# A change to a kernel

A Trainium2 kernel in raw Bass. Each change is traced through the code before it is run; then its result is given, and at the end why.

## The inputs

The reference program's inputs, by name, type and shape:

~~~text
x: float32 [32, 112, 512]
ctx_2048: float32 [32, 375, 512]
mask_BxS2_ik0: int32 [32, 375]
L0_attn_qkv: float32 [512, 1536]
L0_attn_o_proj: float32 [512, 512]
L0_attn_gamma: float32 [512]
L0_attn_beta: float32 [512]
L0_xattn_Wq: float32 [512, 512]
L0_xattn_bq: float32 [512]
L0_xattn_Wk: float32 [512, 512]
L0_xattn_bk: float32 [512]
L0_xattn_Wv: float32 [512, 512]
L0_xattn_bv: float32 [512]
L0_xattn_Wo: float32 [512, 512]
L0_xattn_bo: float32 [512]
L0_xattn_ln_gamma: float32 [512]
L0_xattn_ln_beta: float32 [512]
L0_xattn_residual_scale: float32 []
L0_ffn_w1: float32 [2048, 512]
L0_ffn_b1: float32 [2048]
L0_ffn_w2: float32 [512, 2048]
L0_ffn_b2: float32 [512]
~~~

## The kernel

This version passes the check below. Parts that the changes do not touch are left out, as marked.

~~~python
from contextlib import ExitStack
import concourse.bass as bass
from concourse import mybir
F32 = mybir.dt.float32
F32R = mybir.dt.float32r
BF16 = mybir.dt.bfloat16
I32 = mybir.dt.int32
ALU = mybir.AluOpType
ACT = mybir.ActivationFunctionType
AX_X = mybir.AxisListType.X
AX_XY = mybir.AxisListType.XY
B, S, D = 32, 112, 512
T = 375
TP = 376
P = 128
C = D // P
GB = 4
NG = B // GB
GT = GB * S
# ... lines 20 to 28 left out
ROUND = 12582912.0
# ... lines 30 to 37 left out
def wait(eng, sem, value):
    if isinstance(value, int) and value <= 0:
        return
    eng.wait_ge(sem, value)
def steps(eng, body, n, lead):
    for k in range(lead):
        body(k, k % 2, k // 2)
    with eng.Fori(lead // 2, (n - 2) // 2) as i:
# ... lines 46 to 49 left out
def span(start, n):
    return slice(start, start + n) if isinstance(start, int) else bass.ds(start, n)
class Names:
    def __init__(self, nc, ctx, tag):
        self.nc, self.ctx, self.tag = nc, ctx, tag
    def sb(self, name, shape, dt=F32):
        return self.ctx.enter_context(self.nc.sbuf_tensor(f"{self.tag}_{name}", shape, dt))
    def banks(self, name, n, dt=F32, width=512):
        return [self.ctx.enter_context(self.nc.psum_tensor(f"{self.tag}_{name}{i}", [P, width], dt)) for i in range(n)]
    def sem(self, name):
        if self.tag == "sa":
            LEFT.setdefault("counts", []).append(self.nc.alloc_semaphore(name=f"{self.tag}_{name}"))
            return LEFT["counts"][-1]
        return self.ctx.enter_context(self.nc.semaphore(f"{self.tag}_{name}"))
def row(ap, n=S):
    return ap.rearrange("(a d) -> a d", a=1).broadcast_to([n, ap.shape[0]])
def self_attention(nc, x, wqT, wkT, wvT, wo, gamma, beta, xwq, xbq, w1, w2, xw, ctxT, tokens, wraw, wA, wZ, wQ, w1q, w2q, sw1, sw2, x1_d, q_d):
    stays = ExitStack()
    s = Names(nc, stays, "left")
    xn = [s.sb(f"xn{i}", [P, C, GT], F32R) for i in range(2)]
    qraw, qb = s.sb("qraw", [P, C, D]), s.sb("qb", [P, 5, C, S])
    x1_out, q_out = s.sem("x1_out"), s.sem("q_out")
    LEFT.update(w2q=w2q, stays=stays, cx=[t[:, :, 0:TP] for t in xn], wo=(qraw, xw[2]), x1_out=x1_out, q_out=q_out, qb=qb)
    with ExitStack() as ctx:
        n = Names(nc, ctx, "sa")
        ident = n.sb("ident", [P, P])
        causal = n.sb("causal", [S, GB, S])
        half = n.sb("half", [P, GB])
# ... lines 78 to 87 left out
        xnT = n.sb("xnT", [P, C, GT])
        gT = n.sb("gT", [P, C, GT])
        qa = n.sb("qa", [P, 3, C, S])
        sc = n.sb("sc", [S, GB, S])
        pr = n.sb("pr", [S, GB, S])
        pT = n.sb("pT", [S, GB, S])
        nmax, rsum, rinv = n.sb("nmax", [S, GB]), n.sb("rsum", [S, GB]), n.sb("rinv", [S, GB])
        nbias = n.sb("nbias", [S, GB])
        st, mv, ve, rstd = (n.sb("st", [S, GB, 6]), n.sb("mv", [S, GB, 2]), n.sb("ve", [S, GB]), n.sb("rstd", [S, GB]))
        st1, mv1, ve1, rstd1 = (n.sb("st1", [P, GB, 6]), n.sb("mv1", [P, GB, 2]), n.sb("ve1", [P, GB]), n.sb("rstd1", [P, GB]))
# ... lines 98 to 121 left out
        x_v = x.rearrange("(g b) s d -> g s b d", b=GB)
# ... lines 123 to 125 left out
        LAST = NG - 1
# ... lines 127 to 132 left out
        def pieces(g):
            lo = g * GT % D
            n0 = min(GT, D - lo)
            return [(0, n0, lo)] + ([(n0, GT - n0, 0)] if n0 < GT else [])
        def batches(g):
            return slice(g // 2 * 8, g // 2 * 8 + 3) if g % 2 == 0 else slice(g // 2 * 8 + 3, g // 2 * 8 + 8)
        @block.sync
        def _(sp):
            for c in range(C):
                for k, w in enumerate((wqT, wkT)):
                    sp.dma_start(raw[k][:, c, :], w[:, c, :]).then_inc(w_in[c], 16)
            sp.dma_start(xh[0], x_v[0]).then_inc(x0_in, 16)
            for k, w in enumerate((wvT, wo)):
# ... lines 146 to 161 left out
            for g in range(NG):
                if g + 2 < NG:
                    sp.wait_ge(u_int, g + 2)
                    unit(g + 2)
                elif g + 2 == NG:
                    sp.wait_ge(u_int, NG)
# ... lines 168 to 185 left out
                if g + 2 < NG:
# ... lines 187 to 191 left out
            sp.wait_ge(x1_ok, tile0(NG))
            sp.dma_start(x1_t[:, tile0(LAST):tile0(NG), :], own[1][:, 0:tiles(LAST), :]).then_inc(x1_out, 16)
            for h in range(2):
                sp.wait_ge(q_ok, 4 * LAST + 2 * h + 2)
                half_q = slice(h * 2 * S, (h + 1) * 2 * S)
                sp.dma_start(q_v[:, batches(LAST), half_q], q_s[1][:, :, half_q]).then_inc(q_out, 16)
        @block.gpsimd
        def _(pool):
# ... lines 200 to 205 left out
            nc.gpsimd.affine_select(out=causal[:], in_=causal[:], compare_op=ALU.is_ge, fill=-3.0e38, base=0,
                                    pattern=[[0, GB], [-1, S]], channel_multiplier=1).then_inc(const_ok, 1)
            def norm(g):
                pool.wait_ge(ve_ok, g + 1)
                nc.gpsimd.tensor_tensor(rstd[:], ve[:], half[0:S, 0:GB], ALU.pow).then_inc(rstd_ok, 1)
# ... lines 211 to 214 left out
            for g in range(NG):
# ... lines 216 to 223 left out
        def _(act):
            def product_high(k):
                act.wait_ge(prod_done, k + 1)
                w = wA if k < 4 else wZ
                nc.scalar.copy(w[0][:, k % 4, :], bG[k][:, 0:D]).then_inc(prod_hi, 1)
            def queries(g, chunks=range(C)):
                for c in chunks:
# ... lines 231 to 234 left out
                    if g % 2 == 0:
                        nc.scalar.activation(qa[:, :, c, :], by_batch(bank[:, 0:3 * S]), ACT.Identity, bias=bq[:, c:c + 1])
                        end = nc.scalar.activation(qb[:, 0, c, 0:columns(g) - 3 * S], bank[:, 3 * S:columns(g)], ACT.Identity, bias=bq[:, c:c + 1])
                    else:
                        nc.scalar.activation(qb[:, 0, c, S - columns(g) + GT:S], bank[:, 0:columns(g) - GT], ACT.Identity, bias=bq[:, c:c + 1])
                        end = nc.scalar.activation(qb[:, 1:5, c, :], by_batch(bank[:, columns(g) - GT:columns(g)]), ACT.Identity, bias=bq[:, c:c + 1])
                    end.then_inc(q_ok, 1)
            def x1_high(g):
                for c in range(C):
# ... lines 244 to 246 left out
                    nc.scalar.copy(x1T[0][:, c, 0:columns(g)], bX[c][:, 0:columns(g)]).then_inc(x1hi_ok, 1)
            def unit(g, f):
                if g % 2 == 0:
                    act.wait_ge(u_turn, 2 * g + f + 1)
                    nc.scalar.copy(w1q[:, f, g // 2 * D:(g // 2 + 1) * D], bW[:, 0:D]).then_inc(u_ok, 1)
            def turned(g):
                for c in range(C):
# ... lines 254 to 257 left out
                    nc.scalar.activation(xnT[:, c, :], bX[c][:, 0:GT], ACT.Identity,
                                         bias=bet[:, c:c + 1], scale=gam[:, c:c + 1]).then_inc(xnT_ok, 1)
            def mixed(g):
                for c in range(C):
                    act.wait_ge(ut_done, 4 * g + c + 1)
                    nc.scalar.activation(gT[:, c, :], bX[c][:, 0:GT], ACT.Identity,
                                         bias=bet[:, c:c + 1], scale=gam[:, c:c + 1]).then_inc(u32_ok, 1)
                    for at, size, to in pieces(g):
                        high = nc.scalar.activation(u[0][:, c, to:to + size], bX[c][:, at:at + size], ACT.Identity,
                                                    bias=bet[:, c:c + 1], scale=gam[:, c:c + 1])
                    high.then_inc(uhi_ok, 1)
            def body(g):
                for c in range(C):
                    act.wait_ge(g_done, 4 * g + c + 1)
                    wait(act, ulo_ok, 4 * (g - 1) + c + 1)
                    nc.scalar.copy(gT[:, c, :], bM[c % 2][:, 0:GT]).then_inc(g_ok, 1)
# ... lines 274 to 281 left out
                for j in range(GB):
                    nc.scalar.activation(pr[:, j, :], sc[:, j, :], ACT.Exp, bias=nbias[:, j:j + 1], scale=ASCALE,
# ... lines 284 to 290 left out
                nc.scalar.copy(pT[:, :, :].rearrange("p b s -> p (b s)"), bP[0:S, 0:GT]).then_inc(pt_ok, 1)
# ... lines 292 to 304 left out
            for g in range(NG):
# ... lines 306 to 309 left out
            act.wait_ge(g_done, 4 * NG)
            nc.scalar.copy(xn[0][:, :, 0:TP], wraw[:, :, 0:TP]).then_inc(chi_ok, 1)
# ... lines 312 to 315 left out
        def _(dve):
# ... lines 317 to 321 left out
            def statistics(g):
# ... lines 323 to 326 left out
                for j in range(GB):
# ... lines 328 to 330 left out
                for j in range(GB):
                    nc.vector.bn_aggr(mv[:, j, :], st[:, j, :]).then_inc(stat, 1)
                dve.wait_ge(stat, 8 * g + 8)
                nc.vector.tensor_scalar(ve[:], mv[:, :, 1], EPS, None, ALU.add).then_inc(ve_ok, 1)
            def normalise(g):
                dve.wait_ge(rstd_ok, g + 1)
                for j in range(GB):
                    nc.vector.tensor_scalar(xh[g % 2][:, j, :], xh[g % 2][:, j, :], mv[:, j, 0:1], rstd[:, j:j + 1],
                                            ALU.subtract, ALU.mult).then_inc(xhat_ok, 1)
            def results(g):
                dve.wait_ge(r_in[g % 2], 16 * (g // 2 + 1))
                for k in range(tiles(g)):
# ... lines 343 to 345 left out
                    nc.vector.scalar_tensor_tensor(out=tile, in0=bM[k % 2][:, 0:D], scalar=0.5, in1=tile,
                                                   op0=ALU.mult, op1=ALU.add).then_inc(res_ok, 1)
                    dve.wait_ge(res_ok, i + 1)
                    nc.vector.bn_stats(st1[:, k, :], tile).then_inc(stat1, 1)
            def x1_moments(g):
# ... lines 351 to 355 left out
                nc.vector.tensor_scalar(ve1[:, 0:tiles(g)], mv1[:, 0:tiles(g), 1], EPS / 4, None, ALU.add).then_inc(ve1_ok, 1)
            def x1_norm(g):
                dve.wait_ge(rstd1_ok, g + 1)
                for k in range(tiles(g)):
                    tile = own[g % 2][:, k, :]
                    nc.vector.tensor_scalar(tile, tile, mv1[:, k, 0:1], rstd1[:, k:k + 1], ALU.subtract, ALU.mult).then_inc(x1_ok, 1)
# ... lines 362 to 374 left out
            def unit(g):
                par, pair = g % 2, g // 2
                nch = C if par == 0 else 1
                scale = sw1[:, pair * C:pair * C + C] if par == 0 else sw2[:, pair:pair + 1]
# ... lines 379 to 382 left out
                nc.vector.tensor_scalar(wstep[:, 0:nch], wmax[:, 0:nch], 1.0 / QMAX, QEPS, ALU.mult, ALU.max).then_inc(u_step, 1)
                dve.wait_ge(u_step, 3 * g + 2)
                nc.vector.tensor_copy(scale, wstep[:, 0:nch])
                nc.vector.reciprocal(winv[:, 0:nch], wstep[:, 0:nch]).then_inc(u_step, 1)
                dve.wait_ge(u_step, 3 * g + 3)
                for c in range(C):
                    k = c if par == 0 else 0
                    nc.vector.tensor_scalar(wraw[:, c, :], wraw[:, c, :], winv[:, k:k + 1], ROUND, ALU.mult,
                                            ALU.add).then_inc(u_round, 1)
                dve.wait_ge(u_round, 4 * g + 4)
                if par == 0:
                    wait(dve, u_turn, 4 * pair)
                    nc.vector.tensor_scalar(wint[:], flat, -ROUND, None, ALU.add).then_inc(u_int, 1)
                else:
                    nc.vector.tensor_scalar(w2q[:, :, pair * P:(pair + 1) * P], flat.rearrange("p (m i) -> p m i", m=M), -ROUND, None,
                                            ALU.add).then_inc(u_int, 1)
# ... lines 399 to 411 left out
            def body(g):
# ... lines 413 to 418 left out
                else:
                    dve.wait_ge(g_done, 4 * NG)
# ... lines 421 to 425 left out
                nc.vector.tensor_tensor(sc[:].rearrange("p b s -> p (b s)"), bS[0:S, 0:GT],
                                        causal[:].rearrange("p b s -> p (b s)"), ALU.add).then_inc(sc_ok, 1)
# ... lines 428 to 430 left out
                nc.vector.tensor_scalar(nbias[:], nmax[:], -ASCALE, None, ALU.mult).then_inc(nb_ok, 1)
# ... lines 432 to 436 left out
                for j in range(GB):
                    nc.vector.tensor_scalar(pr[:, j, :], pr[:, j, :], rinv[:, j:j + 1], None, ALU.mult).then_inc(pn_ok, 1)
# ... lines 439 to 460 left out
            for g in range(NG):
# ... lines 462 to 472 left out
        def _(pe):
            def product(out, lhs, rhs, done, late=None):
                order = [(c, k) for c in range(C) for k in range(3)] if late is None else [(c, k) for k in range(3) for c in range(C)]
                for i, (c, k) in enumerate(order):
# ... lines 477 to 479 left out
                    mm = nc.tensor.matmul(out, lhs(l, c), rhs(r, c), start=i == 0, stop=i == len(order) - 1)
# ... lines 481 to 535 left out
            def turned(g):
                pe.wait_ge(xhat_ok, 4 * g + 4)
                for c in range(C):
# ... lines 539 to 544 left out
                    for j in range(GB):
                        mm = nc.tensor.transpose(bX[c][:, j * S:(j + 1) * S], xh[g % 2][:, j, c * P:(c + 1) * P], ident[0:S, 0:S])
                    mm.then_inc(tx_done, 1)
            def mixed(g):
                pe.wait_ge(pt_ok, g + 1)
                for c in range(C):
# ... lines 551 to 554 left out
                    for j in range(GB):
                        mm = nc.tensor.matmul(bX[c][:, j * S:(j + 1) * S], xh[g % 2][:, j, c * P:(c + 1) * P], pT[:, j, :], start=True, stop=True)
                    mm.then_inc(ut_done, 1)
            def body(g):
                pe.wait_ge(xlo_ok, 4 * g + 4)
                for c in range(C):
# ... lines 561 to 570 left out
                    product(bM[c % 2][:, 0:GT], lambda l, k: wA[l][:, k, c * P:(c + 1) * P],
# ... lines 572 to 578 left out
                for j in range(GB):
# ... lines 580 to 597 left out
                for j in range(GB):
# ... lines 599 to 621 left out
            for g in range(NG):
# ... lines 623 to 629 left out
def cross_attention(nc, ctxT, maskT, craw, w, bk, bv, bo, ln_gamma, ln_beta, rscale, x1_d, q_d, x2_d, x2_first, amax):
    later = ExitStack()
    x2_out = [later.enter_context(nc.semaphore(f"left_x2_out{p}")) for p in range(2)]
    LEFT.update(later=later, x2_out=x2_out)
    with ExitStack() as ctx:
# ... lines 635 to 696 left out
        def _(sp):
# ... lines 698 to 710 left out
            sp.wait_ge(x1_out, 16 * NG)
            sp.dma_start(wraw_o[:], xwo).then_inc(wo_in, 16)
            sp.wait_ge(q_out, 16 * (NG + 1))
            def body(b, par, pair):
# ... lines 715 to 724 left out
                if isinstance(b, int) and b == B - 2:
                    sp.dma_start(x2_first[:], x2_d[0:GB].rearrange("b s d -> s b d")).then_inc(first_in, 16)
# ... lines 727 to 731 left out
        def _(pool):
# ... lines 733 to 739 left out
            def x1_beta(t):
# ... lines 741 to 743 left out
                nc.gpsimd.tensor_tensor(x1[t % 2][:], x1[t % 2][:], bet[:], ALU.add).then_inc(x1b_ok, 1)
# ... lines 745 to 750 left out
            def body(b, par, pair):
                tail = tile_of(b - 1)
                for h in range(C):
                    if h == 3 and tail is not None and not last(b):
                        norm2(tail)
                    if not (last(b) and h >= 2):
                        pool.wait_ge(pr_ok, 12 * b + 3 * h + 3)
                        wait(pool, ps_ok, 4 * b + h)
                        nc.gpsimd.tensor_tensor(psum01[:], third(h, 0), third(h, 1), ALU.add).then_inc(p01_ok, 1)
                        pool.wait_ge(p01_ok, 4 * b + h + 1)
                        wait(pool, sum_done, 4 * b + h - 1)
                        nc.gpsimd.tensor_tensor(psum[h % 2][:], psum01[:], third(h, 2), ALU.add).then_inc(ps_ok, 1)
# ... lines 763 to 772 left out
        def _(act):
            def split_high(b, par):
# ... lines 775 to 777 left out
                nc.scalar.copy(cx[par][0], craw).then_inc(chi_ok, 1)
            act.wait_ge(bk_in, 16 * NFIRST)
            def keys(b, m):
                act.wait_ge(k_done, 4 * b + m + 1)
                nc.scalar.activation(kf[:, m, :], bKV[0][:, 0:TP], ACT.Identity, bias=bkt[:, m:m + 1]).then_inc(k_ok, 1)
            def values(b, par, t):
# ... lines 784 to 786 left out
                nc.scalar.copy(v[par][:, t, :], bKV[1][0:TW, 0:D]).then_inc(v_ok, 1)
# ... lines 788 to 791 left out
            def body(b, par, pair):
                for h in range(C):
# ... lines 794 to 797 left out
                    nc.scalar.activation(pr[h][:], bSC[0:TW, :, 0:TC * S], ACT.Exp, scale=XSCALE).then_inc(exp_ok, 1)
# ... lines 799 to 809 left out
            for i, ints, bank in w2_blocks:
                act.wait_ge(w2_turn, i + 1)
                nc.scalar.copy(ints, bank.rearrange("p (m o) -> p m o", m=M2)).then_inc(w2_ok, 1)
        @block.vector
        def _(dve):
# ... lines 815 to 820 left out
            nc.vector.tensor_scalar(keep[:], keep[:], 0.5, E50, ALU.is_gt, ALU.mult).then_inc(top_ok, 1)
# ... lines 822 to 825 left out
            nc.vector.tensor_tensor(rs2[:], rs[:], rs[:], ALU.mult).then_inc(top_ok, 1)
# ... lines 827 to 832 left out
            def attended(b, h):
# ... lines 834 to 838 left out
                nc.vector.tensor_tensor(at[:], bank[:, 0:S], rinv[:], ALU.mult).then_inc(at_ok, 1)
# ... lines 840 to 842 left out
                for lo, size, to in pieces(b):
                    hi = nc.vector.tensor_scalar(cT[0][:, h, to:to + size], at[:, lo:lo + size], bvt[:, h:h + 1], None, ALU.add)
                hi.then_inc(cthi_ok, 1)
                dve.wait_ge(cthi_ok, s + 1)
                for lo, size, to in pieces(b):
                    low = nc.vector.scalar_tensor_tensor(out=cT[1][:, h, to:to + size], in0=at[:, lo:lo + size], scalar=bvt[:, h:h + 1],
                                                         in1=cT[0][:, h, to:to + size].bitcast(F32), op0=ALU.add, op1=ALU.subtract)
                low.then_inc(ctlo_ok, 1)
            def tail1(t, mv=mv, st=st):
                if t == 0:
                    dve.wait_ge(small_in, 16 * NSMALL)
                    dve.wait_ge(q_out, 16 * (NG + 1))
                dve.wait_ge(o_done, t + 1)
                nc.vector.tensor_tensor(dl, bKV[1][:, 0:D], bot[:], ALU.add).then_inc(dl_ok, 1)
# ... lines 857 to 862 left out
                nc.vector.tensor_scalar(ve[:], mv[:, 1:2], rs2[:, 0:1], EPS, ALU.mult, ALU.add).then_inc(ve_ok, 1)
                nc.vector.scalar_tensor_tensor(out=dl, in0=dl, scalar=mv[:, 0:1], in1=gam[:], op0=ALU.subtract,
                                               op1=ALU.mult).then_inc(y_ok, 1)
            def tail2(t):
                dve.wait_ge(rstd_ok, t + 1)
                nc.vector.tensor_tensor(rr[:], rstd[:], rs[:], ALU.mult).then_inc(rr_ok, 1)
# ... lines 869 to 871 left out
                nc.vector.scalar_tensor_tensor(out=x1[t % 2][:], in0=dl, scalar=rr[:, 0:1], in1=x1[t % 2][:], op0=ALU.mult,
                                               op1=ALU.add).then_inc(y2_ok, 1)
# ... lines 874 to 879 left out
                nc.vector.tensor_scalar(ve2[:], mv[:, 1:2], EPS, None, ALU.add).then_inc(ve2_ok, 1)
            def tail3(t):
                dve.wait_ge(rstd2_ok, t + 1)
                nc.vector.tensor_scalar(x1[t % 2][:], x1[t % 2][:], mv[:, 0:1], rstd2[:, 0:1], ALU.subtract, ALU.mult).then_inc(x2_ok, 1)
# ... lines 884 to 929 left out
        def _(pe):
            def keys(b, par, m):
                wait(pe, k_ok, 4 * b + m)
                for c in range(C):
                    for k, (l, r) in enumerate(PASSES):
# ... lines 935 to 937 left out
            def values(b, par, t):
# ... lines 939 to 942 left out
                for c in range(C):
                    for k, (l, r) in enumerate(PASSES):
# ... lines 945 to 947 left out
            def output(b, chunks=range(C)):
                t = tile_of(b)
                own = slice(t % CR * P, t % CR * P + P)
# ... lines 951 to 957 left out
                for c in chunks:
                    if last(b):
                        pe.wait_ge(ctlo_ok, 4 * b + c + 1)
                    for k, (l, r) in enumerate(PASSES):
# ... lines 962 to 996 left out
            def body(b, par, pair):
                for h in range(C):
# ... lines 999 to 1003 left out
                    for t in range(TC):
                        for j in range(NJ):
                            own = slice(j * HD, (j + 1) * HD)
# ... lines 1007 to 1028 left out
                    if h >= 2 and not last(b):
                        values(b + 1, 1 - par, h - 2)
            every(body)
            attend(B - 1, 1, C - 2)
            sums(B - 1, C - 2)
            output(B - 1, range(0, 2))
            attend(B - 1, 1, C - 1)
            sums(B - 1, C - 1)
            output(B - 1, range(2, C))
            pe.wait_ge(const_ok, 4)
            pe.wait_ge(exp_ok, C * B)
            for i, ints, bank in w2_blocks:
                wait(pe, w2_ok, i - NJ + 1)
                for m in range(M2):
                    mm = nc.tensor.transpose(bank[:, m * P:(m + 1) * P], ints[:, m, :], identb[:])
                mm.then_inc(w2_turn, 1)
    LEFT["stays"].close()
def ffn(nc, w1q, w2q, sw1, sw2, b1, b2, x2_d, x2_first, amax, h_d, out):
    with ExitStack() as ctx:
        n = Names(nc, ctx, "ff")
        HALF = RES * GT
        hr = n.sb("hr", [P, M, HALF])
        Q4, M2 = M // 4, M // 2
        hs = n.sb("hs", [P, 2, Q4 * GT])
        TU = UT * P
        NU = B * S // TU
        NUH = HALF // TU
        acc = [w1q[:, p, :].bitcast(F32).rearrange("p (j d) -> p j d", j=UT) for p in range(3)]
        MA = 10
        PIECES = ((0, 1), (1, 2), (2, 4), (4, 8), (8, 12), (12, 16))
        ident, identf, ones = n.sb("ident", [P, P], BF16), n.sb("identf", [P, P]), n.sb("ones", [P, P])
        xt1 = n.sb("xt1", [P, GB, D])
        xt = [x2_first, xt1[0:S]]
        xr = [xt1[:, UT * p:UT * p + UT, :] for p in range(2)]
        xqs = n.sb("xqs", [P, GB * D], BF16)
        xq = xqs[0:S].rearrange("s (b d) -> s b d", b=GB)
        xqT = [n.sb(f"xqT{p}", [P, C, GT], BF16) for p in range(2)]
        hq = n.sb("hq", [P, 2, M, TU], BF16)
        W = Q4 * GT
        hqf = hq[:].rearrange("p u m t -> p (u m t)")
        ring = [hqf[:, 0:2 * W].bitcast(F32), hqf[:, 2 * W:4 * W].bitcast(F32), hs[:, 0, :], hs[:, 1, :]]
        b1t, b2t, s2 = n.sb("b1", [P, M]), n.sb("b2", [P, D]), n.sb("s2", [P, D])
        diag = s2[:].rearrange("p (c q) -> p c q", c=C)
        s1x = n.sb("s1x", [P, M])
        xm = n.sb("xm", [P, 4])
        spread = n.sb("spread", [P, P])
        hm, hx = n.sb("hm", [P, NG * 4 + 2]), n.sb("hx", [P, 4])
        warm = n.sb("warm", [P, 1])
        magic, minus, half = n.sb("magic", [P, 1]), n.sb("minus", [P, 1]), n.sb("half", [P, GB])
        both = xqs[:].bitcast(F32)
        y = [both[:, 0:D], both[:, D:2 * D]]
        st, mv, ve, rstd = n.sb("st", [P, UT, 6]), n.sb("mv", [P, UT, 2]), n.sb("ve", [P, UT]), n.sb("rstd", [P, 3, UT])
        nmean, shift = n.sb("nmean", [P, UT]), n.sb("shift", [P, 3, UT])
        bF = n.banks("bF", 8)
        turn = [bF[4 + k][:].bitcast(BF16) for k in range(C)]
        small_in, b2_in, x_in = n.sem("small_in"), n.sem("b2_in"), [n.sem(f"x_in{p}") for p in range(2)]
        zero_ok, const_ok = n.sem("zero_ok"), n.sem("const_ok")
# ... lines 1086 to 1094 stand in the diff
        q_used, x2_in = n.sem("q_used"), [n.sem(f"x2_in{p}") for p in range(2)]
        y_ok, y2_ok, st_ok, mv_ok, ve_ok, rstd_ok, o_ok, o_out = (n.sem("y_ok"), n.sem("y2_ok"), n.sem("st_ok"), n.sem("mv_ok"),
                                                                   n.sem("ve_ok"), n.sem("rstd_ok"), n.sem("o_ok"), [n.sem(f"o_out{p}") for p in range(3)])
        x2b_ok, pow_ok, o_last = n.sem("x2b_ok"), n.sem("pow_ok"), n.sem("o_last")
        block = ctx.enter_context(nc.Block())
        x_v = x2_d.rearrange("(g b) s d -> g s b d", b=GB)
        xr_v = x2_d.rearrange("b s d -> (b s) d").rearrange("(u j p) d -> u p j d", j=UT, p=P)
        out_v = out.rearrange("b s d -> (b s) d").rearrange("(u j p) d -> u p j d", j=UT, p=P)
        h_v = h_d.rearrange("g k p w -> (g k p w)").rearrange("(p m t) -> p m t", p=P, m=M)
        def last(g):
            return isinstance(g, int) and g == NG - 1
        def round_tokens(eng, on, g, par):
            wait(eng, x_in[par], 8 * (g - par) + (16 if par else 0))
            for j in range(GB):
# ... lines 1109 to 1115 stand in the diff
            return hr[:, lo:hi, i * TU:(i + 1) * TU]
        def narrowed(eng, u):
            eng.wait_ge(hq_ok[0], u + len(PIECES))
            wait(eng, hq_ok[1], u)
        def groups(eng, body, start, stop):
            for g in range(start, min(start + 2, stop)):
                body(g, g % 2)
            if stop - start > 4:
                with eng.Fori(start // 2 + 1, stop // 2) as g:
                    body(g * 2, 0)
                    body(g * 2 + 1, 1)
            else:
                for g in range(start + 2, stop):
                    body(g, g % 2)
# ... lines 1130 to 1138 stand in the diff
                sp.dma_start(xt[par][:], x_v[g]).then_inc(x_in[par], 16)
            def spill(g, par):
                for k in range(4):
                    sp.wait_ge(h_ok, M * g + Q4 * (k + 1))
                    sp.dma_start(h_v[:, Q4 * k:Q4 * (k + 1), (g - RES) * GT:(g - RES + 1) * GT],
                                 ring[k].rearrange("p (m t) -> p m t", m=Q4)).then_inc(h_out[k], 16)
                    if k == 0 and g + 2 < NG:
                        load_x(g + 2, par)
            load_x(1, 1)
            sp.dma_start(b1t[:], b1).then_inc(small_in, 16)
            sp.dma_start(b2t[:], row(b2, P)).then_inc(b2_in, 16)
            for g in range(2, RES + 2):
                load_x(g, g % 2)
# ... lines 1152 to 1158 stand in the diff
            def hidden_back(i):
                u, k = divmod(i, 4)
                if k == 0:
                    narrowed(sp, u)
                own = (slice(None), slice(Q4 * k, Q4 * (k + 1)), slice(u * TU, (u + 1) * TU))
                sp.dma_start(hr[own], h_v[own]).then_inc(h_in[u], 16)
            sent = 0
            for u in range(NU):
                wait(sp, y2_ok, UT * (u - 1))
                sp.dma_start(xr[u % 2], xr_v[u]).then_inc(x2_in[u % 2], 16)
                if u >= 3:
                    results(u - 3)
                while sent < min(4 * NUH, (5 * u + 6) // 2):
                    hidden_back(sent)
                    sent += 1
            results(NU - 3)
            results(NU - 2)
            for j in range(UT):
                sp.wait_ge(o_last, j + 1)
                sp.dma_start(out_v[NU - 1][:, j], acc[(NU - 1) % 3][:, j]).then_inc(o_out[(NU - 1) % 3], 16)
            for p in range(3):
                sp.wait_ge(o_out[p], 16 * len(range(p, NU, 3)) + (16 * (UT - 1) if p == (NU - 1) % 3 else 0))
        @block.gpsimd
        def _(pool):
            for i, t in enumerate((identf, ident)):
                nc.gpsimd.memset(t[:], 0.0).then_inc(zero_ok, 1)
                pool.wait_ge(zero_ok, i + 1)
                nc.gpsimd.affine_select(out=t[:], in_=t[:], compare_op=ALU.not_equal, fill=1.0, base=0,
                                        pattern=[[-1, P]], channel_multiplier=1).then_inc(const_ok, 1)
                if i == 0:
                    nc.gpsimd.memset(magic[:], ROUND).then_inc(const_ok, 1)
                    nc.gpsimd.memset(minus[:], -ROUND).then_inc(const_ok, 1)
            nc.gpsimd.memset(ones[:], 1.0).then_inc(const_ok, 1)
# ... lines 1192 to 1198 stand in the diff
                pool.wait_ge(x2_in[u % 2], 16 * (u // 2) + 16)
                for j in range(UT):
                    nc.gpsimd.tensor_tensor(xr[u % 2][:, j, :], xr[u % 2][:, j, :], b2t[:], ALU.add).then_inc(x2b_ok, 1)
            def norm(u):
                pool.wait_ge(ve_ok, u + 1)
                wait(pool, o_ok, UT * (u - 2))
                nc.gpsimd.tensor_scalar(nmean[:], mv[:, :, 0], -1.0, None, ALU.mult).then_inc(pow_ok, 1)
                nc.gpsimd.tensor_tensor(rstd[:, u % 3, :], ve[:], half[:, 0:UT], ALU.pow).then_inc(pow_ok, 1)
                pool.wait_ge(pow_ok, 2 * u + 2)
                nc.gpsimd.tensor_tensor(shift[:, u % 3, :], nmean[:], rstd[:, u % 3, :], ALU.mult).then_inc(rstd_ok, 1)
            def norm_last(u, j):
                pool.wait_ge(ve_ok, u + j + 1)
                if j == 0:
                    pool.wait_ge(o_ok, UT * (u - 2))
                nc.gpsimd.tensor_tensor(rstd[:, u % 3, j:j + 1], ve[:, j:j + 1], half[:, 0:1], ALU.pow).then_inc(rstd_ok, 1)
            pool.wait_ge(b2_in, 16)
            biased(0)
            for u in range(NU):
                if u < NU - 1:
                    biased(u + 1)
                    norm(u)
                else:
                    for j in range(UT):
                        norm_last(u, j)
        @block.scalar
        def _(act):
# ... lines 1225 to 1237 stand in the diff
                act.wait_ge(LEFT["x2_out"][p], 8 * (B * S // P))
            def hidden(g, par, where):
                for k in range(4):
                    for m in range(Q4):
                        i = k * Q4 + m
                        act.wait_ge(h_done, M * g + i + 1)
                        if m == 0 and where is None:
                            wait(act, h_out[k], 16 * (g - RES))
                            wait(act, hm_ok, 4 * (g - 1) + k + 1 if g > RES else 0)
                        dst = hr[:, i, span(g * GT, GT)] if where else ring[k][:, m * GT:(m + 1) * GT]
                        nc.scalar.activation(dst, bF[i % 4][:, 0:GT], ACT.Gelu, bias=b1t[:, i:i + 1],
                                             scale=s1x[:, i:i + 1]).then_inc(h_ok, 1)
            groups(act, lambda g, par: hidden(g, par, True), 0, RES)
            groups(act, lambda g, par: hidden(g, par, None), RES, NG)
            def normalised(u):
                act.wait_ge(rstd_ok, u + 1)
                for j in range(UT):
                    nc.scalar.activation(acc[u % 3][:, j, :], acc[u % 3][:, j, :], ACT.Identity, bias=shift[:, u % 3, j:j + 1],
                                         scale=rstd[:, u % 3, j:j + 1]).then_inc(o_ok, 1)
            act.wait_ge(row_done, 1)
            nc.scalar.copy(s2[:], bF[0][:, 0:D]).then_inc(row_ok, 1)
            act.wait_ge(hsc_ok, 2)
            for lo, hi in PIECES:
                h = hidden_part(0, lo, hi)
                nc.scalar.activation(h, h, ACT.Identity, bias=magic[:, 0:1], scale=hx[:, 3:4]).then_inc(hrnd_ok, 1)
            for k in range(2):
                act.wait_ge(h_out[k], 16 * (NG - RES))
            for u in range(1, NU):
                if u >= NUH:
                    act.wait_ge(h_in[u - NUH], 16 * 4)
                for lo, hi in ((0, MA), (MA, M)):
                    h = hidden_part(u, lo, hi)
                    nc.scalar.activation(h, h, ACT.Identity, bias=magic[:, 0:1], scale=hx[:, 3:4]).then_inc(hrnd_ok, 1)
                act.wait_ge(hrnd_ok, len(PIECES) + 2 * u)
                wait(act, q_used, 2 * (u - 2) + 2)
                nc.scalar.activation(hq[:, u % 2, MA:M, :], hidden_part(u, MA, M), ACT.Identity, bias=minus[:, 0:1]).then_inc(hq_ok[1], 1)
                if u >= 3:
                    normalised(u - 3)
            normalised(NU - 3)
            normalised(NU - 2)
        @block.vector
        def _(dve):
            nc.vector.tensor_reduce(xm[0:S, 0:1], amax[:], AX_X, ALU.max).then_inc(xm_ok, 1)
            dve.wait_ge(xm_ok, 1)
            nc.vector.tensor_copy(spread[0:S, :], xm[0:S, 0:1].broadcast_to([S, P])).then_inc(xsp_ok, 1)
            dve.wait_ge(xt_all, 1)
            nc.vector.tensor_reduce(xm[:, 1:2], bF[0][:, 0:S], AX_X, ALU.max).then_inc(xm_ok, 1)
            dve.wait_ge(xm_ok, 2)
            nc.vector.tensor_scalar(xm[:, 2:3], xm[:, 1:2], 1.0 / QMAX, QEPS, ALU.mult, ALU.max).then_inc(xs_ok, 1)
            dve.wait_ge(xs_ok, 1)
            nc.vector.reciprocal(xm[:, 3:4], xm[:, 2:3]).then_inc(xs_ok, 1)
            dve.wait_ge(xs_ok, 2)
            def absmax(g, par, where):
                for k in range(4):
                    if where:
                        dve.wait_ge(h_ok, M * g + Q4 * (k + 1))
                        nc.vector.tensor_reduce(hm[:, span(4 * g + k, 1)], hr[:, Q4 * k:Q4 * (k + 1), span(g * GT, GT)],
                                                AX_XY, ALU.max, apply_absolute_value=True).then_inc(hm_ok, 1)
                    src = ring[k]
                    ends = () if where else (2, 3, 4) if last(g) and k == 3 else (Q4,)
                    for i, (lo, hi) in enumerate(zip((0,) + ends, ends)):
                        dve.wait_ge(h_ok, M * g + Q4 * k + hi)
                        nc.vector.tensor_reduce(hm[:, span(4 * g + k + i, 1)], src[:, lo * GT:hi * GT], AX_X,
                                                ALU.max, apply_absolute_value=True).then_inc(hm_ok, 1)
                    if k == 1 and not last(g):
                        tokens(g + 1, 1 - par)
            def tokens(g, par):
                wait(dve, h_done, M * (g - 1))
# ... lines 1306 to 1320 stand in the diff
            groups(dve, lambda g, par: absmax(g, par, True), 0, RES)
            groups(dve, lambda g, par: absmax(g, par, None), RES, NG)
            dve.wait_ge(hm_ok, 4 * NG + 2)
            nc.vector.tensor_reduce(hx[:, 0:1], hm[:], AX_X, ALU.max).then_inc(xm_ok, 1)
            dve.wait_ge(xm_ok, 3)
            nc.vector.tensor_copy(spread[:], hx[:, 0:1].broadcast_to([P, P])).then_inc(hsp_ok, 1)
            dve.wait_ge(ht_all, 1)
            nc.vector.tensor_reduce(hx[:, 1:2], bF[1][:, 0:P], AX_X, ALU.max).then_inc(hall_ok, 1)
            dve.wait_ge(hall_ok, 1)
            nc.vector.tensor_scalar(hx[:, 2:3], hx[:, 1:2], 1.0 / QMAX, QEPS, ALU.mult, ALU.max).then_inc(hsc_ok, 1)
            dve.wait_ge(hsc_ok, 1)
            nc.vector.reciprocal(hx[:, 3:4], hx[:, 2:3]).then_inc(hsc_ok, 1)
            for k in range(2):
                dve.wait_ge(h_out[k], 16 * (NG - RES))
            def narrow(u):
                if u == 0:
                    for i, (lo, hi) in enumerate(PIECES):
                        dve.wait_ge(hrnd_ok, i + 1)
                        nc.vector.tensor_scalar(hq[:, 0, lo:hi, :], hidden_part(0, lo, hi), -ROUND, None,
                                                ALU.add).then_inc(hq_ok[0], 1)
                    return
                dve.wait_ge(hrnd_ok, len(PIECES) + 2 * u - 1)
                wait(dve, q_used, 2 * (u - 2) + 2)
                nc.vector.tensor_scalar(hq[:, u % 2, 0:MA, :], hidden_part(u, 0, MA), -ROUND, None, ALU.add).then_inc(hq_ok[0], 1)
            def residual(u, j):
                i = UT * u + j
                dve.wait_ge(q_used, i + 1)
                wait(dve, y2_ok, i - 1)
                nc.vector.tensor_tensor(y[j], bF[i % 8][:, 0:D], s2[:], ALU.mult).then_inc(y_ok, 1)
                dve.wait_ge(x2b_ok, i + 1)
                dve.wait_ge(y_ok, i + 1)
                wait(dve, o_out[u % 3], 16 * (u // 3))
                nc.vector.tensor_tensor(acc[u % 3][:, j, :], y[j], xr[u % 2][:, j, :], ALU.add).then_inc(y2_ok, 1)
                dve.wait_ge(y2_ok, i + 1)
                nc.vector.bn_stats(st[:, j, :], acc[u % 3][:, j, :]).then_inc(st_ok, 1)
            def statistics(u, lo, hi):
                dve.wait_ge(st_ok, UT * u + hi)
                wait(dve, rstd_ok, u)
                for j in range(lo, hi):
                    nc.vector.bn_aggr(mv[:, j, :], st[:, j, :]).then_inc(mv_ok, 1)
                dve.wait_ge(mv_ok, UT * u + hi)
                nc.vector.tensor_scalar(ve[:, lo:hi], mv[:, lo:hi, 1], EPS, None, ALU.add).then_inc(ve_ok, 1)
            narrow(0)
            dve.wait_ge(row_ok, 1)
            nc.vector.tensor_scalar(s2[:], s2[:], hx[:, 2:3], None, ALU.mult).then_inc(hsc_ok, 1)
            narrow(1)
            dve.wait_ge(hsc_ok, 3)
            for u in range(NU - 1):
                residual(u, 0)
                residual(u, 1)
                statistics(u, 0, UT)
                if u + 2 < NU:
                    narrow(u + 2)
            for j in range(UT):
                residual(NU - 1, j)
                statistics(NU - 1, j, j + 1)
            for j in range(UT):
                dve.wait_ge(rstd_ok, NU + j)
                nc.vector.tensor_scalar(acc[(NU - 1) % 3][:, j, :], acc[(NU - 1) % 3][:, j, :], mv[:, j, 0:1], rstd[:, (NU - 1) % 3, j:j + 1],
                                        ALU.subtract, ALU.mult).then_inc(o_last, 1)
        @block.tensor
        def _(pe):
            pe.wait_ge(const_ok, 1)
# ... lines 1384 to 1414 stand in the diff
            pe.wait_ge(xsp_ok, 1)
            nc.tensor.transpose(bF[0][:, 0:S], spread[0:S, :], identf[0:S, 0:S]).then_inc(xt_all, 1)
            pe.wait_ge(const_ok, 6)
            turned_first()
            groups(pe, layer1, 0, NG - 2)
            layer1(NG - 2, 0)
            layer1(NG - 1, 1)
            pe.wait_ge(h_ok, M * NG - 3)
            pe.wait_ge(diag_ok, C)
            for c in range(C):
                mm = nc.tensor.matmul(bF[0][:, c * P:(c + 1) * P], ones[:], diag[:, c, :], start=True, stop=True)
            mm.then_inc(row_done, 1)
            pe.wait_ge(h_ok, M * NG)
            pe.wait_ge(hsp_ok, 1)
            nc.tensor.transpose(bF[1][:, 0:P], spread[:], identf[:]).then_inc(ht_all, 1)
            def part(u, j, lo, hi):
                for m in range(lo, hi):
                    mm = nc.tensor.matmul(bF[(UT * u + j) % 8][:, 0:D], hq[:, u % 2, m, j * P:(j + 1) * P], w2q[:, m, :],
                                          start=m == 0, stop=m == M - 1)
                if hi == M:
                    mm.then_inc(q_used, 1)
            pe.wait_ge(row_ok, 1)
            pe.wait_ge(hall_ok, 1)
            for i, (lo, hi) in enumerate(PIECES):
                pe.wait_ge(hq_ok[0], i + 1)
                for j in range(UT):
                    part(0, j, lo, hi)
            for u in range(1, NU):
                wait(pe, y_ok, UT * (u - 4) + UT)
                narrowed(pe, u)
                for j in range(UT):
                    part(u, j, 0, M)
def build(nc, a, out):
    x1_d = nc.dram_tensor("x1_scratch", [B, S, D], F32, kind="Internal").ap()
    q_d = nc.dram_tensor("q_scratch", [2, B, P, C, S], F32, kind="Internal").ap()
    x2_d = nc.dram_tensor("x2_scratch", [B, S, D], F32, kind="Internal").ap()
    h_d = nc.dram_tensor("h_scratch", [NG - RES, 4, P, M // 4 * GT], F32, kind="Internal").ap()
    weight = lambda ctx, name: [ctx.enter_context(nc.sbuf_tensor(f"{name}{i}", [P, C, D], F32R)) for i in range(2)]
    with ExitStack() as whole:
        w1q, w2q, sw1, sw2, amax = (whole.enter_context(nc.sbuf_tensor(name, shape, dt)) for name, shape, dt in (
            ("w1q", [P, C, HID], BF16), ("w2q", [P, M, D], BF16), ("sw1", [P, M], F32), ("sw2", [P, C], F32),
            ("amax", [S, B], F32)))
        tokens = whole.enter_context(nc.sbuf_tensor("tokens", [S, GB, D], F32))
        with ExitStack() as attention:
            wA, wZ, wQ = weight(attention, "wA"), weight(attention, "wZ"), weight(attention, "wQ")
            wraw = attention.enter_context(nc.sbuf_tensor("wraw", [P, C, D], F32))
            self_attention(nc, a["x"], a["wqT"], a["wkT"], a["wvT"], a["wo"], a["gamma"], a["beta"], a["xwq"], a["xbq"],
                           a["w1"], a["w2"], (a["xwk"], a["xwv"], a["xwo"]), a["ctxT"], tokens, wraw, wA, wZ, wQ, w1q, w2q, sw1, sw2, x1_d, q_d)
            cross_attention(nc, a["ctxT"], a["maskT"], wraw[:, :, 0:TP], {"k": wA, "v": wZ, "o": wQ}, a["xbk"], a["xbv"], a["xbo"],
                            a["ln_gamma"], a["ln_beta"], a["rscale"], x1_d, q_d, x2_d, tokens, amax)
        ffn(nc, w1q, w2q, sw1, sw2, a["b1"], a["b2"], x2_d, tokens, amax, h_d, out)
def kernel(**inputs):
    import numpy as np
    import concourse.bacc as bacc
    from concourse.bass_utils import run_bass_kernel_spmd
    def chunked(w):
# ... lines 1471 to 1501 left out
~~~

## The check

Each version is built for the chip and then run in the instruction-level simulator with its race detector on. The run must end, and the outputs must be finite and agree with the reference within bounds. A version can fail by a data race, a semaphore race, a deadlock, NaN or inf, wrong values, a read of memory that it has not written, or a refusal by the build. The simulator fills memory that was never written with NaN and refuses most reads of bytes that still belong to an earlier tile.

## Change 1, to the kernel above

~~~diff
--- before.py
+++ after.py
@@ -1086,9 +1086,10 @@
         xm_ok, xsp_ok, xt_all, xs_ok = n.sem("xm_ok"), n.sem("xsp_ok"), n.sem("xt_all"), n.sem("xs_ok")
         diag_ok, row_done, row_ok = n.sem("diag_ok"), n.sem("row_done"), n.sem("row_ok")
         xra_ok, xr_ok, xq_ok, xt_done, xqT_ok = n.sem("xra_ok"), n.sem("xr_ok"), n.sem("xq_ok"), n.sem("xt_done"), n.sem("xqT_ok")
-        xqa_ok, xqTa_ok = n.sem("xqa_ok"), n.sem("xqTa_ok")
-        FIRST = ((0, slice(0, D)), (1, slice(0, D)), (2, slice(0, D // 2)))
-        OTHER = ((3, slice(0, D)), (2, slice(D // 2, D)))
+        wide_ok, xqTa_ok = n.sem("wide_ok"), n.sem("xqTa_ok")
+        FIRST = ((0, slice(0, GT)), (1, slice(0, GT)), (2, slice(0, GT // 2)))
+        OTHER = ((3, slice(0, GT)), (2, slice(GT // 2, GT)))
+        wide = [hs[:, c // 2, c % 2 * GT:(c % 2 + 1) * GT] for c in range(C)]
         h_done, h_ok, hm_ok, h_out = n.sem("h_done"), n.sem("h_ok"), n.sem("hm_ok"), [n.sem(f"h_out{k}") for k in range(4)]
         hsp_ok, ht_all, hall_ok, hsc_ok = n.sem("hsp_ok"), n.sem("ht_all"), n.sem("hall_ok"), n.sem("hsc_ok")
         h_in, hrnd_ok, hq_ok = [n.sem(f"h_in{i}") for i in range(NUH)], n.sem("hrnd_ok"), [n.sem(f"hq_ok{i}") for i in range(2)]
@@ -1109,7 +1110,7 @@
                 on.tensor_scalar(xt[par][:, j, :], xt[par][:, j, :], xm[0:S, 3:4], ROUND, ALU.mult, ALU.add).then_inc(xr_ok, 1)
             wait(eng, xt_done, 4 * g)
             for j in range(GB):
-                eng.wait_ge(xr_ok, 4 * g + j)
+                eng.wait_ge(xr_ok, 4 * (g - 1) + j + 1)
                 on.tensor_scalar(xq[:, j, :], xt[par][:, j, :], -ROUND, None, ALU.add).then_inc(xq_ok, 1)
         def hidden_part(u, lo, hi):
             i = u % NUH
@@ -1130,9 +1131,9 @@
         @block.sync
         def _(sp):
             def load_x(g, par):
-                wait(sp, xq_ok, 4 * (g - 1))
+                wait(sp, xq_ok, 4 * (g - 2))
                 if g == 2:
-                    sp.wait_ge(xqa_ok, len(OTHER))
+                    sp.wait_ge(xt_done, C)
                 if g == NG - 1:
                     for p in range(2):
                         sp.wait_ge(LEFT["x2_out"][p], 8 * (B * S // P))
@@ -1152,7 +1153,7 @@
             groups(sp, spill, RES, NG)
             for k in range(4):
                 sp.wait_ge(h_out[k], 16 * (NG - RES))
-            sp.wait_ge(xq_ok, 4 * NG)
+            sp.wait_ge(xq_ok, 4 * (NG - 1))
             def results(u):
                 sp.wait_ge(o_ok, UT * u + UT)
                 sp.dma_start(out_v[u], acc[u % 3]).then_inc(o_out[u % 3], 16)
@@ -1192,7 +1193,7 @@
             nc.gpsimd.memset(half[:], -0.5).then_inc(const_ok, 1)
             pool.wait_ge(const_ok, 6)
             pool.wait_ge(xs_ok, 3)
-            pool.wait_ge(xq_ok, 4)
+            pool.wait_ge(xqT_ok, 4)
             for g in range(1, NG):
                 round_tokens(pool, nc.gpsimd, g, g % 2)
             def biased(u):
@@ -1225,13 +1226,11 @@
             act.wait_ge(const_ok, 3)
             nc.scalar.activation(warm[:], magic[:], ACT.Gelu)
             act.wait_ge(xs_ok, 2)
-            for i, (j, cols) in enumerate(OTHER):
-                nc.scalar.activation(xt[0][:, j, cols], xt[0][:, j, cols], ACT.Identity, bias=magic[0:S, 0:1], scale=xm[0:S, 3:4]).then_inc(xra_ok, 1)
+            for i, (c, cols) in enumerate(OTHER):
+                act.wait_ge(xt_done, c + 1)
+                nc.scalar.activation(wide[c][:, cols], bF[4 + c][:, cols], ACT.Identity, bias=magic[:, 0:1], scale=xm[:, 3:4]).then_inc(xra_ok, 1)
                 act.wait_ge(xra_ok, i + 1)
-                nc.scalar.activation(xq[:, j, cols], xt[0][:, j, cols], ACT.Identity, bias=minus[0:S, 0:1]).then_inc(xqa_ok, 1)
-            for c in range(2, C):
-                act.wait_ge(xt_done, c + 1)
-                nc.scalar.copy(xqT[0][:, c, :], turn[c][:, 0:GT]).then_inc(xqTa_ok, 1)
+                nc.scalar.activation(xqT[0][:, c, cols], wide[c][:, cols], ACT.Identity, bias=minus[:, 0:1]).then_inc(xqTa_ok, 1)
             act.wait_ge(small_in, 16)
             act.wait_ge(xs_ok, 3)
             for p in range(2):
@@ -1306,15 +1305,12 @@
                 for c in range(C):
                     dve.wait_ge(xt_done, 4 * g + c + 1)
                     nc.vector.tensor_copy(xqT[par][:, c, :], turn[c][:, 0:GT]).then_inc(xqT_ok, 1)
-            for j, cols in FIRST:
-                nc.vector.tensor_scalar(xt[0][:, j, cols], xt[0][:, j, cols], xm[0:S, 3:4], ROUND, ALU.mult, ALU.add).then_inc(xr_ok, 1)
-            for i, (j, cols) in enumerate(FIRST):
-                dve.wait_ge(xr_ok, i + 1)
-                nc.vector.tensor_scalar(xq[:, j, cols], xt[0][:, j, cols], -ROUND, None, ALU.add).then_inc(xq_ok, 2 if i == 2 else 1)
+            for i, (c, cols) in enumerate(FIRST):
+                dve.wait_ge(xt_done, c + 1)
+                nc.vector.tensor_scalar(wide[c][:, cols], bF[4 + c][:, cols], xm[:, 3:4], ROUND, ALU.mult, ALU.add).then_inc(wide_ok, 1)
+                dve.wait_ge(wide_ok, i + 1)
+                nc.vector.tensor_scalar(xqT[0][:, c, cols], wide[c][:, cols], -ROUND, None, ALU.add).then_inc(xqT_ok, 2 if i == 2 else 1)
             nc.vector.tensor_scalar(s1x[:], sw1[:], xm[:, 2:3], None, ALU.mult).then_inc(xs_ok, 1)
-            for c in range(2):
-                dve.wait_ge(xt_done, c + 1)
-                nc.vector.tensor_copy(xqT[0][:, c, :], turn[c][:, 0:GT]).then_inc(xqT_ok, 3 if c else 1)
             dve.wait_ge(const_ok, 6)
             for c in range(C):
                 nc.vector.tensor_scalar(diag[:, c, :], identf[:], sw2[:, c:c + 1], None, ALU.mult).then_inc(diag_ok, 1)
@@ -1384,31 +1380,30 @@
             def turn_block(c, j):
                 return nc.tensor.transpose(turn[c][:, j * S:(j + 1) * S], xq[:, j, c * P:(c + 1) * P], ident[0:S, 0:S])
             def turned(g):
-                pe.wait_ge(xq_ok, 4 * g + 4)
+                pe.wait_ge(xq_ok, 4 * g)
                 pe.wait_ge(xqT_ok, 4 * g)
                 for c in range(C):
                     for j in range(GB):
                         mm = turn_block(c, j)
                     mm.then_inc(xt_done, 1)
             def turned_first():
-                for j, sem, count in ((0, xq_ok, 1), (1, xq_ok, 2), (3, xqa_ok, 1), (2, xq_ok, 4)):
-                    pe.wait_ge(sem, count)
-                    if j == 2:
-                        pe.wait_ge(xqa_ok, len(OTHER))
-                    for c in range(C):
-                        mm = turn_block(c, j)
-                        if j == 2:
-                            mm.then_inc(xt_done, 1)
+                for c in range(C):
+                    for j in range(GB):
+                        mm = nc.tensor.transpose(bF[4 + c][:, j * S:(j + 1) * S], xt[0][:, j, c * P:(c + 1) * P], identf[0:S, 0:S])
+                    mm.then_inc(xt_done, 1)
             def layer1(g, par):
                 early = isinstance(g, int) and g == 0
                 if not early:
                     pe.wait_ge(xqT_ok, 4 * g + 4)
                 for m in range(M):
                     wait(pe, h_ok, M * g + m - 3)
-                    for c in range(C):
+                    order = (0, 3, 1, 2) if early and m == 0 else range(C)
+                    for i, c in enumerate(order):
                         if early and m == 0:
-                            pe.wait_ge(xqT_ok if c < 2 else xqTa_ok, (1, 4, 1, 2)[c])
-                        mm = nc.tensor.matmul(bF[m % 4][:, 0:GT], w1q[:, c, m * P:(m + 1) * P], xqT[par][:, c, :], start=c == 0, stop=c == C - 1)
+                            pe.wait_ge(xqTa_ok if c == 3 else xqT_ok, (1, 2, 4, 1)[c])
+                            if c == 2:
+                                pe.wait_ge(xqTa_ok, 2)
+                        mm = nc.tensor.matmul(bF[m % 4][:, 0:GT], w1q[:, c, m * P:(m + 1) * P], xqT[par][:, c, :], start=i == 0, stop=i == C - 1)
                     mm.then_inc(h_done, 1)
                     if m == 11 and not last(g):
                         turned(g + 1)
~~~

### Trace

1. The hunks, in order.
- Hunk 1: `xqa_ok` is replaced by `wide_ok`; `FIRST` and `OTHER` now index chunks c and columns of GT=448; `wide[c]` is a new view of `hs`.
- Hunk 2: the `xr_ok` wait in `round_tokens` becomes `4 * (g - 1) + j + 1`.
- Hunk 3: `load_x` waits `xq_ok >= 4 * (g - 2)`, and at g=2 `xt_done >= C`.
- Hunk 4: the sync queue's final `xq_ok` wait becomes 28.
- Hunk 5: Pool's start wait moves from `xq_ok` to `xqT_ok >= 4`.
- Hunk 6: ScalarE reads `bF[6]`, `bF[7]`, writes `wide` and `xqT[0]`; `xra_ok`, `xqTa_ok`.
- Hunk 7: VectorE reads `bF[4..6]`, writes `wide` and `xqT[0]`; `wide_ok`, `xqT_ok`.
- Hunk 8: `turned` waits `xq_ok >= 4 * g`; `turned_first` transposes fp32 `xt[0]` into `bF[4 + c]`; the first accumulation group runs in order (0, 3, 1, 2).

2. Operands. `hs` is `[P, 2, Q4 * GT]`. The definition of M is left out; `PIECES` ends at 16 and `h_ok` counts M per group, which gives M=16, Q4=4, a row of 1792. `wide[3]` is `hs[:, 1, 448:896]`, in bounds. The transpose reads `xt[0][:, j, c*128:(c+1)*128]`, 112 by 128 fp32, with `identf[0:S, 0:S]` fp32, and writes 128 by 112 fp32 at columns up to 448 of a 512-column bank. `identf` is complete at `const_ok >= 1`, the first PE wait. `xm[:, 3:4]` is written on all 128 partitions by `reciprocal(xm[:, 3:4], xm[:, 2:3])`; both engines wait `xs_ok >= 2` first. `magic` and `minus` are `[P, 1]`, behind `const_ok >= 3`. `xt[0]` is `x2_first`, loaded in `cross_attention`; the wait on `first_in` is left out. No tensor is added, so space is unchanged.

3. Counts of `xq_ok` and `xr_ok`. Group 0 no longer increments either. Pool handles g=1..7 with four increments each, so both stand at 4g after group g. The `xr_ok` wait is j+1 at g=1, 12+j+1 at g=4, 28 at g=7, j=3: each is the instruction that wrote `xt[par][:, j, :]`. `turned(g)` needs `xq` of group g: 4, 16, 28 for g=1, 4, 7, as written. The final wait of 28 is reachable. `load_x(g)` overwrites the buffer of group g-2: g=3 waits 4, g=7 waits 20, both matching. At g=2 the value 0 is skipped, and the only reader of `xt[0]` is now `turned_first`, covered by `xt_done >= 4`. These counts agree.

4. Counts of `xqT_ok` and `xqTa_ok`. VectorE takes `xqT_ok` to 1, 2, 4; ScalarE takes `xqTa_ok` to 1 (c=3), 2 (upper half of c=2). In `layer1(0)` at m=0: c=0 waits `xqT_ok >= 1`, c=3 waits `xqTa_ok >= 1`, c=1 waits `xqT_ok >= 2`, c=2 waits `xqT_ok >= 4` and `xqTa_ok >= 2`. Every value is one the semaphore takes. `start=i == 0` sits on the first matmul issued, `stop` on the last, so the group sums all four chunks. `tokens(1)` continues from 4 to 8, which `layer1(1)` waits for. No cycle appears.

5. Does anything overwrite `bF[4..7]` early? `turned(1)` is issued at m=11 of group 0, behind the PE's waits on `xqT_ok >= 4` and `xqTa_ok >= 2`. Each of those increments is on an instruction that itself waited for `wide_ok` or `xra_ok`, the PSUM readers. The overwrite is ordered.

6. Does `wide` collide with `ring[2]` and `ring[3]`, the same `hs` bytes? The ring is first written by ScalarE in `hidden(RES, ...)` after `h_done >= M * RES + i + 1`. Those matmuls come after `layer1(0)`'s waits on the last reads of `wide`. The four views, and the two halves of `wide[2]`, are disjoint in SBUF, and each is written before it is read. `xqT[0][:, 2, :]` is likewise written in disjoint halves. Nothing is open here.

7. Removed waits. Pool's `xq_ok >= 4` is replaced by `xqT_ok >= 4`; `xq` is first written at g=1, still behind `xt_done >= 4`, and group 0 no longer reads it. The PE's waits on `xq_ok` and `xqa_ok` in `turned_first` go, together with the in-place rounding of `xt[0]`. Those waits also placed the old transposes after `xs_ok >= 2`; the new ones read neither `xm` nor `bF[0]`.

8. Who reads bank `bF[6]`, and when? VectorE at i=2: `dve.wait_ge(xt_done, 3)`, then `tensor_scalar(wide[2][:, 0:224], bF[6][:, 0:224], ...)`. ScalarE at i=1: `act.wait_ge(xt_done, 3)`, then `activation(wide[2][:, 224:448], bF[6][:, 224:448], ...)`. Both cover all 128 partitions, so all four quadrants. Before this change VectorE read only `turn[0]`, `turn[1]` and ScalarE only `turn[2]`, `turn[3]`: one engine per bank.

9. Is there an order between the two reads? ScalarE's waits before its read are `const_ok >= 3`, `xs_ok >= 2`, `xt_done >= 4`, `xra_ok >= 1`, `xt_done >= 3`. `xs_ok` reaches 2 at the `reciprocal`, ahead of VectorE's `FIRST` loop; `act.wait_ge(xs_ok, 3)` stands after the loop. VectorE's waits from `xs_ok >= 2` up to its read are that one, `xt_done` and `wide_ok`; none is incremented by ScalarE. Both loops start from `xs_ok >= 2`: ScalarE reaches `bF[6]` as its third instruction, VectorE as its fifth, with no link in either direction. The Trainium skill, "PSUM — Partial Sum Buffer", states that two engines on one bank and quadrant at once raise `PSUM_COLLISION`, a ScalarE read against a VectorE read included and at disjoint columns too, and that guarding goes by bank and quadrant, not by address. The split at `GT // 2` is a split by address. The pair is an unordered bank access on every schedule. Lines left out at the top of these engine blocks are few and precede both loops.

10. Forecast. Apart from the definition of M and the wait on `first_in`, which are left out, the semaphore counts, the accumulation flags, the operands and the reuse of `hs` and `bF[4..7]` all close on printed lines. One fault remains: ScalarE and VectorE read the two halves of `bF[6]` with no wait between them. The check counts a PSUM bank conflict as a data race. How the detector treats two reads at disjoint columns the Trainium skill does not say, and the values would be right if it lets them through. The run is expected to stop on the `bF[6]` conflict in the first group of `ffn`.

Verdict before the run: it fails with a data race (chance of passing: 30 in 100).

### Result

The version failed with a data race.

~~~text
PsumBankConflict: PSUM bank conflict (core 0): Activation READ(ff_bF6) and the earlier DVE READ(ff_bF6) both use PSUM bank 6, partitions 0-31, and nothing orders them: the earlier instruction is DVE instruction #1915 and engine Activation is only synchronized with DVE instructions through #1910.
Prior Instruction I-17239 : DVE TensorScalarPtr wait:S[ff_xt_done]>=3 out=[dt.float32@ff_hs_set+1792:[[3584, 128], [1, 224]]] in=[dt.float32@ff_bF6_set:[[512, 128], [1, 224]], dt.float32@ff_xm_set+3:[[4, 128], [1, 1]], 12582912] op0=AluOpType.mult reverse0=False op1=AluOpType.add reverse1=False apply_transpose=False is_tensor_scalar_addr=False is_scalar_tensor_tensor=False is_tensor_tensor_scan=False negate_second_output=False  update:S[ff_wide_ok]++1
Current Instruction I-16810 : ACT Activation wait:S[ff_xt_done]>=3 out=[dt.float32@ff_hs_set+2016:[[3584, 128], [1, 224]]] in=[dt.float32@ff_bF6_set+224:[[512, 128], [1, 224]], dt.float32@ff_magic_set:[[1, 128], [1, 1]], dt.float32@ff_xm_set+3:[[4, 128], [1, 1]], 0] func=ActivationFunctionType.Identity  update:S[ff_xra_ok]++1
~~~

## Trying a fix

Steps 8 and 9 found this fault. The Activation READ of `ff_bF6` at offset 224 is ScalarE's `c == 2` read in `OTHER`; the earlier DVE READ, instruction #1915, is VectorE's third `FIRST` read. Activation is synchronized only through #1910, so it needs `wide_ok >= 3`.

~~~diff
--- before.py
+++ after.py
@@ -1228,4 +1228,6 @@
             act.wait_ge(xs_ok, 2)
             for i, (c, cols) in enumerate(OTHER):
+                if c == 2:
+                    act.wait_ge(wide_ok, len(FIRST))
                 act.wait_ge(xt_done, c + 1)
                 nc.scalar.activation(wide[c][:, cols], bF[4 + c][:, cols], ACT.Identity, bias=magic[:, 0:1], scale=xm[:, 3:4]).then_inc(xra_ok, 1)
~~~

VectorE's three `wide_ok` increments sit on its reads of `bF[4]`, `bF[5]` and `bF[6]`, so 3 means that the `bF[6]` read is complete. VectorE's loop waits on nothing from ScalarE, so no cycle arises. `bF[7]` has one reader, and the PE's return to these banks follows both engines' increments. No space or count changes. The remaining risk is a second fault in left-out lines or in the new fp32 transposes. Chance of passing: 91 in 100.

The patched version passed the check.

The pass confirms the new `wide_ok` wait, though the patched version was not run on a chip. It cures the fault: VectorE's `bF[6]` read completes before ScalarE's starts, while ScalarE's earlier `bF[7]` read does not wait for it. It gives up the overlap of the two `bF[6]` reads. "`bF[7]` has one reader" is true of the first group, where the reader is ScalarE; over the whole of `ffn` the bank has two, since VectorE reads it later, in `tokens` and in `residual`. Other hunks were not tested alone.

## Why change 1 failed

The rule that decides the case is in the Trainium skill, "PSUM — Partial Sum Buffer": two engines must not use one bank and quadrant at once, read against read and at disjoint columns included. In the earlier kernel the split piece, `j=2` of `xt[0]`, lay in SBUF, and in the first group each `turn[c]` had one reading engine. A chip would be harmed whenever the reads overlap: that page reports `PSUM_COLLISION` and wrong data for colliding readers.

The trace in hindsight. The forecast was right, and steps 8 and 9 decided it. The count of VectorE's read as its fifth loop instruction fits #1910 to #1915. The result settles step 10's doubt: the detector refuses two engines' unordered reads at disjoint columns of one bank and quadrant. Step 2 inferred M=16; the message confirms the row of 1792 (`ff_hs_set+1792`, stride 3584, and 1792+224=2016). Step 8's statement that VectorE read only `turn[0]`, `turn[1]` and ScalarE only `turn[2]`, `turn[3]` is too wide: that division holds for the first group alone, since `tokens` on VectorE reads all four `turn[c]` in later groups. Step 9's remark on left-out lines at the top of the engine blocks is false: in `ffn` the ScalarE and VectorE blocks are printed in full up to both loops, partly in the diff, and no line there orders the pair.

To carry over. When a change moves a column split between ScalarE and VectorE from SBUF onto PSUM, list the engines that use each bank and quadrant: accesses by two engines, reads of disjoint columns included, need an order between them, or must lie in different banks or different quadrants.
